# A change to a kernel

A Trainium2 kernel in raw Bass. Each change is traced through the code before it is run; then its result is given, and at the end why.

## The kernel

This version passes the check below. Parts that the changes do not touch are left out, as marked.

~~~python
import concourse.bass as bass
from concourse import mybir
from contextlib import ExitStack
F32 = mybir.dt.float32
BF16 = mybir.dt.bfloat16
I32 = mybir.dt.int32
ALU = mybir.AluOpType
ACT = mybir.ActivationFunctionType
AX = mybir.AxisListType
P = 128
B, T, D = 4, 1024, 256
N = B * T
KD = D // P
CH = 512
NCH = N // CH
TT = CH // P
H16, HD16 = 16, 16
H64, HD64 = 4, 64
CAUSAL_W = 0.7
META_W = (0.9 - 0.8) / 0.2 * 0.3
# ... lines 21 to 23 left out
class Steps:
    def __init__(self, sem, names, passed):
        self.passed = passed
        self.sem, self.names, self.n, self.at = sem, list(names), len(names), 0
        self.index = {x: k for k, x in enumerate(self.names)}
    def start(self, eng):
        eng.sem_inc(self.sem, self.n)
    def value(self, i, name, back=0):
        return (i + (1 - back)) * self.n + (self.index[name] + 1)
    def wait(self, eng, i, name, back=0, alone=False):
        eng.wait_ge(self.sem, self.value(i, name, back))
        if alone:
            apart(eng, self.passed)
    def done(self, ins, name):
        self.turn(name)
        return ins.then_inc(self.sem, 1)
# ... lines 40 to 45 left out
class Count:
    def __init__(self, sem):
        self.sem, self.base = sem, 0
    def wait(self, eng, value):
        eng.wait_ge(self.sem, self.base + value)
    def up(self, ins, by=1):
        return ins.then_inc(self.sem, by)
    def start(self, eng, by):
        eng.sem_inc(self.sem, by)
class Moves:
    def __init__(self, sem, n=1, credit=1):
        self.sem, self.n, self.credit = sem, n, credit
    def start(self, eng):
        eng.sem_inc(self.sem, 16 * self.n)
    def wait(self, eng, i, back=0):
        eng.wait_ge(self.sem, (i + (1 + self.credit - back)) * (16 * self.n))
    def done(self, dma):
        return dma.then_inc(self.sem, 16)
class Stage:
    def __init__(self, nc, ctx, name, passed):
        self.nc, self.ctx, self.name = nc, ctx, name
        self.passed = passed
    def sb(self, name, shape, dt=F32):
        return self.ctx.enter_context(self.nc.sbuf_tensor(f"{self.name}_{name}", shape, dt))
    def ps(self, name, shape, dt=F32):
        return self.ctx.enter_context(self.nc.psum_tensor(f"{self.name}_{name}", shape, dt))
    def sem(self, name):
        return self.ctx.enter_context(self.nc.semaphore(f"{self.name}_{name}"))
    def steps(self, name, names):
        return Steps(self.sem(name), names, self.passed)
    def moves(self, name, n=1, credit=1):
        return Moves(self.sem(name), n, credit)
    def block(self):
        return self.ctx.enter_context(self.nc.Block())
def rows(w):
    return w.rearrange("(k p) n -> p k n", p=P)
def column(v):
    return v.rearrange("(k p) -> p k", p=P)
# ... lines 84 to 87 left out
def load_all(eng, pairs, sem):
    for dst, src in pairs:
        eng.dma_start(dst, src, allow_slow_non_contiguous=True).then_inc(sem, 16)
    return 16 * len(pairs)
def fill_identity(nc, pool, ident, made, before=0):
    nc.gpsimd.memset(ident, 0.0).then_inc(made, 1)
    pool.wait_ge(made, before + 1)
    nc.gpsimd.affine_select(out=ident, in_=ident, compare_op=ALU.not_equal, fill=1.0, base=0,
                            pattern=[[-1, P]], channel_multiplier=1).then_inc(made, 1)
def split_exactly(nc, dve, steps, i, job, full, rest, parts):
    last = full
    for c, part in enumerate(parts):
        steps.done(nc.vector.tensor_copy(part, last), (*job, "part", c))
        if c + 1 < len(parts):
            steps.wait(dve, i, (*job, "part", c))
            steps.done(nc.vector.tensor_tensor(rest, last, part, ALU.subtract), (*job, "rest", c))
            steps.wait(dve, i, (*job, "rest", c))
            last = rest
def split_names(job, parts):
    names = []
    for c in range(parts):
        names.append((*job, "part", c))
        if c + 1 < parts:
            names.append((*job, "rest", c))
    return names
def project_hidden(nc, io, scr):
# ... lines 114 to 129 stand in the diff
        BANKS = 7
        bank = [st.ps(f"bank{i}", [P, CH]) for i in range(BANKS)]
        modps = st.ps("modps", [P, KD])
# ... lines 133 to 135 left out
        dve_names = []
        for job in jobs:
            dve_names += [job] * (job[1] not in on_act)
            dve_names += split_names(job, PARTS[job[1]]) if job[1] in PARTS else []
        mm = st.steps("mm", jobs)
        act_s = st.steps("act", [x for x in jobs if x[1] in on_act])
# ... lines 142 to 148 stand in the diff
        weights = [(w["q"][:], rows(io["L0_attn_Wq"])), (w["k"][:], rows(io["L0_attn_Wk"])), (w["mod"][:], rows(io["cg_W16"])),
                   (w["q2"][:], rows(ca)[:, :, 0:D]), (w["k2"][:], rows(ca)[:, :, D:2 * D]),
                   (wv[:, :, 0:D], rows(io["L0_attn_Wv"])), (wv[:, :, D:2 * D], rows(ca)[:, :, 2 * D:3 * D]),
# ... lines 152 to 159 left out
        def _(sp):
# ... lines 161 to 163 left out
            with sp.Fori(0, NCH // 2) as i:
                for j in range(2):
                    here = slice(j * CH, (j + 1) * CH)
                    for kind, n in PARTS.items():
                        for m in range(KD):
# ... lines 169 to 184 stand in the diff
            for m in range(KD):
                nc.tensor.matmul(modps[:, m:m + 1], am[:, m * P:(m + 1) * P], cons[:, :], start=True, stop=True)\
                    .then_inc(s_modps, 1)
            mm.start(pe)
            with pe.Fori(0, NCH // 2) as i:
                for n, job in enumerate(jobs):
# ... lines 191 to 193 left out
                    before, back = bank_before(jobs, BANKS, n)
                    emptied(before).wait(pe, i, before, back)
# ... lines 196 to 203 left out
        def _(act):
            act.wait_ge(s_modb, 2)
            act_s.start(act)
            with act.Fori(0, NCH // 2) as i:
                for n, job in enumerate(jobs):
                    j, kind, m = job
                    if kind not in on_act:
                        continue
                    mm.wait(act, i, job)
# ... lines 213 to 222 stand in the diff
        @block.vector
        def _(dve):
# ... lines 225 to 228 left out
            nc.vector.tensor_tensor(modb[:], modb[:], modps[:], ALU.add).then_inc(s_modb, 1)
            dve_s.start(dve)
# ... lines 231 to 237 stand in the diff
                    if kind == "q":
                        mm.wait(dve, i, job)
                        act_s.wait(dve, i, (j, "mod", m))
# ... lines 241 to 252 left out
        def _(pool):
            with pool.Fori(0, NCH // 2) as i:
                for j in range(2):
                    mm.wait(pool, i, (j, *LAST), back=1)
                    loaded[j].done(pool.dma_start(xT[j][:], rows(io["hT"])[:, :, bass.ts(i * 2 + j, CH)]))
def attention(nc, passed, counts, name, hd, q, k, parts_q, parts_k, v, out):
    SL, KT, HALF = 4, T // P, T // CH
    heads = N * D // T // hd
    GROUPS = heads // SL
    wide = hd == 64
    unit = 1 if wide else SL
    SHIFT = 64 if wide else 96
    NSH = 1 if wide else 2
    NLOAD = 7 if wide else 13
    SCALE = float(hd) ** -0.5
    with ExitStack() as ctx:
        st = Stage(nc, ctx, name, passed)
        dt = F32 if wide else BF16
        qs = [st.sb(f"q{s}", [SHIFT + NSH, T], dt) for s in range(SL)]
        ks = [st.sb(f"k{s}", [SHIFT + NSH, T], dt) for s in range(SL)]
# ... lines 273 to 275 left out
        VC = 96 if wide else 32
        vs = [st.sb(f"v{s}", [P, KT, VC]) for s in range(SL)]
        ident = st.sb("ident", [P, P], dt)
        probs = [st.sb(f"probs{s}", [P, T]) for s in range(4)]
        mx = st.sb("mx", [P, KT, HALF])
        mxr = st.sb("mxr", [P, KT])
        shift = [st.sb(f"shift{s}", [P, KT, NSH], dt) for s in range(2)]
        got = st.sb("got", [P, T])
        inv = st.sb("inv", [P, T])
        res = st.sb("res", [P, T])
        sc = [st.ps(f"scores{s}", [P, T]) for s in range(2)]
        sm = [st.ps(f"maxima{s}", [P, CH]) for s in range(HALF)]
        acc = st.ps("acc", [P, T])
        c = counts
        s_made, s_set, s_load = c["made"], c["set"], [c[f"load{s}"] for s in range(SL)]
        s_sm, s_red, s_fold, s_shift = c["maxima_scored"], c["reduced"], c["folded"], c["shift_ready"]
        s_mt, s_mtc = c["shift_turned"], c["shift_placed"]
        s_sc, s_exp, s_pv = c["scored"], c["exped"], c["values_done"]
        s_got, s_norm, s_nrm, s_st = c["got"], c["normed"], c["inverted"], c["stored"]
        block = st.block()
# ... lines 296 to 333 left out
            def store(g, j):
                u = g * (SL // unit) + j // unit
                s_norm.wait(sp, u + 2)
                if wide:
                    sp.dma_start(out[bass.ds(u * hd, hd), :], res[0:hd, :]).then_inc(s_st.sem, 16)
                else:
                    for x in range(SL):
                        for h in range(HALF):
                            at, cols = narrow_place(x, h)
                            sp.dma_start(out[bass.ds(u * (SL * hd) + x * hd, hd), h * CH:(h + 1) * CH], res[at:at + hd, cols]).then_inc(s_st.sem, 16)
# ... lines 344 to 381 left out
            def turn_shift(g, j):
                s_shift.wait(pe, g * SL + (j + 1))
                for h in range(HALF):
                    for t in range(KT // HALF):
                        last = nc.tensor.matmul(sm[h][SHIFT:SHIFT + NSH, t * P:(t + 1) * P],
                                                shift[j % 2][:, h * (KT // HALF) + t, :], ident[:], start=True, stop=True)
                    last.then_inc(s_mt.sem, 1)
# ... lines 389 to 430 left out
            def place_shift(g, j):
                s = j % SL
                for h in range(HALF):
                    s_mt.wait(act, g * (SL * HALF) + (j * HALF + h + 1))
                    nc.scalar.activation(qs[s][SHIFT:SHIFT + NSH, h * CH:(h + 1) * CH], sm[h][SHIFT:SHIFT + NSH, :],
                                         ACT.Copy).then_inc(s_mtc.sem, 1)
# ... lines 437 to 456 left out
        def _(dve):
# ... lines 458 to 461 left out
            PIECE = T // KT
# ... lines 463 to 512 left out
        def _(pool):
            fill_identity(nc, pool, ident[:], s_made.sem, s_made.base)
            s_norm.start(pool, 1)
            r = 64 if wide else P
            with pool.Fori(0, heads // unit) as u:
                s_nrm.wait(pool, u * (KT + 1) + (KT + 1))
                s_st.wait(pool, u * (16 * NST) + 16 * NST)
                nc.gpsimd.tensor_tensor(res[0:r, :], got[0:r, :], inv[0:r, :], ALU.mult).then_inc(s_norm.sem, 1)
        units = heads // unit
        added = {"made": 2, "set": 1, "maxima_scored": heads * KT * HALF, "reduced": heads * KT * HALF,
                 "folded": heads * (FOLD - 1), "shift_ready": heads, "shift_turned": heads * HALF, "shift_placed": heads * HALF,
                 "scored": heads * KT, "exped": heads * KT + EXP0, "values_done": heads * KT + PV0, "got": units + 1,
                 "normed": units + 1, "inverted": (KT + 1) * units, "stored": 16 * NST * (units + 1)}
        for x, n in added.items():
# ... lines 527 to 532 stand in the diff
    return {x: Count(ctx.enter_context(nc.semaphore("attention_" + x))) for x in names}
# ... lines 534 to 540 stand in the diff
        plain = [st.sb(f"plain{j}", [P, KD, CH]) for j in range(2)]
# ... lines 542 to 550 stand in the diff
        kinds = [(x, m) for x in ("mix", "q", "k") for m in range(KD)] + [("v", t) for t in range(TT)]
        jobs = [(j, *x) for j in range(2) for x in kinds]
# ... lines 553 to 566 stand in the diff
        weights = [(w["mix"][:], rows(io["L0_attn_ca_Wout"])), (w["q"][:], rows(win)[:, :, 0:D]), (w["k"][:], rows(win)[:, :, D:2 * D]),
                   (w["v"][:], rows(win)[:, :, 2 * D:3 * D]), (bias["mix"][:], column(io["L0_attn_ca_bout"])),
# ... lines 569 to 572 left out
        def _(sp):
# ... lines 574 to 576 left out
            with sp.Fori(0, B) as i:
                for j in range(2):
# ... lines 579 to 597 stand in the diff
                for j in range(2):
                    here = slice(j * CH, (j + 1) * CH)
                    dve_s.wait(pool, i, (j, "mix", KD - 1), back=1)
                    loaded[j].done(pool.dma_start(causal[j][:], rows(scr["ctx2"][bass.ds(i * D, D), here])))
                    loaded[j].done(pool.dma_start(plain[j][:], rows(scr["ctx1"][bass.ds(i * D, D), here])))
        @block.tensor
        def _(pe):
            pe.wait_ge(s_w, 16 * len(weights))
            mm.start(pe)
            with pe.Fori(0, B) as i:
                for n, job in enumerate(jobs):
# ... lines 609 to 613 left out
                    before, back = bank_before(jobs, BANKS, n)
# ... lines 615 to 624 left out
        def _(act):
            act.wait_ge(s_b, 1)
            act_s.start(act)
            with act.Fori(0, B) as i:
                for n, job in enumerate(jobs):
                    j, kind, m = job
                    if kind == "v":
                        continue
                    mm.wait(act, i, job)
                    if kind == "mix":
# ... lines 635 to 644 stand in the diff
            dve.wait_ge(s_w, 16 * len(weights))
            nc.vector.tensor_scalar(b_scaled[:], bias["mix"][:], CAUSAL_W, None, ALU.mult).then_inc(s_b, 1)
            dve_s.start(dve)
            with dve.Fori(0, B) as i:
                for n, job in enumerate(jobs):
                    j, kind, m = job
                    if kind == "mix":
                        act_s.wait(dve, i, job)
                        if m == 0:
                            loaded[j].wait(dve, i)
                            stored["mix"].wait(dve, 2 * i + j, back=1)
# ... lines 656 to 658 left out
                    elif kind == "v":
                        if m == 0:
# ... lines 661 to 671 stand in the diff
def norm_start(nc, dve, dve_s, i, j, y, stats, mv, var, tiles=TT, summed=True):
    for t in range(tiles):
# ... lines 674 to 676 left out
    for t in range(tiles):
        dve_s.wait(dve, i, (j, "stats", t), alone=True)
# ... lines 679 to 681 left out
def norm_end(nc, dve, dve_s, act_s, i, j, y, mv, std, inv, out, tiles=TT):
# ... lines 683 to 688 left out
def meta_output(nc, io, scr):
    with ExitStack() as ctx:
        st = Stage(nc, ctx, "close", scr["passed"])
        w = {x: st.sb("w_" + x, [P, KD, D]) for x in ("mix", "out")}
        b_mix, b_scaled, b_out = st.sb("b_mix", [P, KD]), st.sb("b_scaled", [P, KD]), st.sb("b_out", [P, D])
        ident = st.sb("ident", [P, P])
        plain = [st.sb(f"plain{j}", [P, KD, CH]) for j in range(2)]
        meta = [st.sb(f"meta{j}", [P, KD, CH]) for j in range(2)]
# ... lines 697 to 703 left out
        var, std, inv = st.sb("var", [P, TT]), st.sb("std", [P, TT]), st.sb("inv", [P, TT])
        BANKS = 8
        bank = [st.ps(f"bank{i}", [P, CH]) for i in range(BANKS)]
# ... lines 707 to 709 left out
        act_names, dve_names = [], []
# ... lines 711 to 713 left out
        act_s, dve_s = st.steps("act", act_names), st.steps("dve", dve_names)
        pool_s = st.steps("pool", [(j, t) for j in range(2) for t in range(TT)])
        taken = lambda job: (dve_s, (job[0], "summed", job[2])) if job[1] == "out" else (act_s, job)
        loaded = [st.moves(f"loaded{j}", 3, credit=0) for j in range(2)]
        stored, storedT = st.moves("stored"), st.moves("storedT")
        s_w, s_b, s_made = st.sem("weights"), st.sem("bias"), st.sem("made")
        block = st.block()
# ... lines 721 to 827 left out
def experts_top2(nc, io, scr):
    E = 8
    NONE = 3e38
    with ExitStack() as ctx:
        st = Stage(nc, ctx, "top2", scr["passed"])
        wg, wu, wd = (st.sb(n, [P, E, KD, D]) for n in ("wg", "wu", "wd"))
        wr, br = st.sb("wr", [P, KD, E]), st.sb("br", [P, E])
        first = st.sb("first", [P, E])
        ident = st.sb("ident", [P, P])
        xT = [st.sb(f"xT{j}", [P, KD, CH]) for j in range(2)]
        x = [st.sb(f"x{j}", [P, TT, D]) for j in range(2)]
        logit, eq, rank, sel1, sel2, rest = (st.sb(n, [P, TT, E]) for n in ("logit", "eq", "rank", "sel1", "sel2", "rest"))
# ... lines 840 to 846 left out
        var, std, inv = st.sb("var", [P, TT]), st.sb("std", [P, TT]), st.sb("inv", [P, TT])
        bank = [st.ps(f"bank{i}", [P, CH]) for i in range(8)]
# ... lines 849 to 859 left out
        act_names, dve_names = [], []
# ... lines 861 to 869 left out
        mm, act_s, dve_s = st.steps("mm", jobs), st.steps("act", act_names), st.steps("dve", dve_names)
# ... lines 871 to 879 left out
        loaded = [st.moves(f"loaded{j}", 2, credit=0) for j in range(2)]
        stored, storedT = st.moves("stored"), st.moves("storedT")
        s_w, s_made = st.sem("weights"), st.sem("made")
        block = st.block()
# ... lines 884 to 900 left out
        def _(pool):
            fill_identity(nc, pool, ident[:], s_made)
            nc.gpsimd.iota(first[:], pattern=[[-1, E]], base=E, channel_multiplier=0, allow_small_or_imprecise_dtypes=True).then_inc(s_made, 1)
            with pool.Fori(0, NCH // 2) as i:
                for j in range(2):
                    chunk = bass.ts(i * 2 + j, CH)
                    mm.wait(pool, i, (j, "g", E - 1, KD - 1), back=1)
                    mm.wait(pool, i, (j, "u", E - 1, KD - 1), back=1)
                    loaded[j].done(pool.dma_start(xT[j][:], rows(scr["x1T"])[:, :, chunk]))
                    dve_s.wait(pool, i, (j, "acc", 0, TT - 1), back=1)
                    loaded[j].done(pool.dma_start(x[j][:], scr["x1"][chunk, :].rearrange("(t p) n -> p t n", p=P)))
# ... lines 912 to 997 left out
                    step("rest", V.scalar_tensor_tensor(rest[:], sel1[:], -NONE, logit[:], ALU.mult, ALU.add))
# ... lines 999 to 1028 left out
HP = H16 // HH
# ... lines 1030 to 1036 left out
def memory_projections(nc, io, scr):
    with ExitStack() as ctx:
        st = Stage(nc, ctx, "mproj", scr["passed"])
        wq, wkv = st.sb("wq", [P, KD, D]), st.sb("wkv", [P, KD, 2 * D])
        ident = st.sb("ident", [P, P])
# ... lines 1042 to 1046 left out
        length2, length, bounded, inv = (st.sb(n, [P, TT * H16]) for n in ("length2", "length", "bounded", "inv"))
        A = st.sb("A", [P, HH, SUB, HP, SUB])
        S = st.sb("S", [P, HH, SUB, HP * HD16])
# ... lines 1050 to 1052 left out
        bank = [st.ps(f"bank{i}", [P, CH]) for i in range(8)]
# ... lines 1054 to 1070 left out
        dve_names = []
# ... lines 1072 to 1078 left out
        act_s, dve_s = st.steps("act", act_names), st.steps("dve", dve_names)
        pool_s = st.steps("pool", [("far", n) for n in range(len(far))] + [(x, i) for i in range(SUB - 1, 0, -1) for x in ("share", "rows")])
        PARTS = ((0, 0, HP), (1, 0, HP // 2), (1, HP // 2, HP))
        loaded = st.moves("loaded", credit=0)
        stored = {x: st.moves("stored_" + x, HH if x in ("v", "s") else 1) for x in ("q", "v", "kT", "s")}
        s_w, s_made, s_alpha = st.sem("weights"), st.sem("made"), st.sem("alpha")
        block = st.block()
# ... lines 1086 to 1123 left out
        by_token = lambda out, i: out[:, 0:HP * i * HD16].rearrange("p (h j e) -> p h j e", h=HP, e=HD16)
# ... lines 1125 to 1257 left out
    G = nc.gpsimd
    G.memset(blocks, 1.0).then_inc(made, 1)
    pool.wait_ge(made, before + 1)
    G.affine_select(out=blocks, in_=blocks, compare_op=ALU.is_ge, fill=0.0, base=0, pattern=[[-HD16, HP]], channel_multiplier=1).then_inc(made, 1)
    pool.wait_ge(made, before + 2)
    G.affine_select(out=blocks, in_=blocks, compare_op=ALU.is_ge, fill=0.0, base=HD16 - 1, pattern=[[HD16, HP]], channel_multiplier=-1).then_inc(made, 1)
def memory_steps(nc, io, scr):
    SPC = C64 // SUB
    W = 32
    with ExitStack() as ctx:
        st = Stage(nc, ctx, "steps", scr["passed"])
# ... lines 1269 to 1281 left out
        s_w, s_made, s_gate, s_zero = st.sem("raw"), st.sem("made"), st.sem("gates"), st.sem("zeroed")
        steps = [(j, u) for j in range(2) for u in range(SPC)]
        before = lambda j, u: (steps[steps.index((j, u)) - 1], (j, u) == (0, 0))
        mm = st.steps("mm", [(*s, x, h) for s in steps for x, h in (("Y", 0), ("N", 1), ("N", 0), ("Y", 1))])
        dve_names = []
# ... lines 1287 to 1289 left out
        dve_s = st.steps("dve", dve_names)
        pool_s = st.steps("pool", ["v0", "v1"])
        act_s = st.steps("act", ["kT0", "kT1"])
        ROWS, KEYS = 2 * B, HH
        loaded = [st.moves(f"loaded{j}", ROWS + KEYS) for j in range(2)]
        stored = [st.moves(f"stored{j}") for j in range(2)]
        block = st.block()
# ... lines 1297 to 1321 left out
        def _(pool):
            fill_blocks(nc, pool, blocks[:], s_made, 0)
            pool.wait_ge(s_gate, 3)
            nc.gpsimd.tensor_scalar(beta_row[:].rearrange("p (h d) -> p h d", d=HD16), beta[:].unsqueeze(2).broadcast_to([P, H16, HD16]),
                                    2.0, None, ALU.mult).then_inc(s_gate, 1)
            pool.wait_ge(s_gate, 4)
            pool_s.start(pool)
            with pool.Fori(0, NC64 // 2) as i:
                for j in range(2):
                    loaded[j].wait(pool, i)
                    pool_s.done(nc.gpsimd.tensor_tensor(v[j][:], v[j][:], beta_row[:].unsqueeze(1).broadcast_to([P, SPC, D]), ALU.mult), f"v{j}")
        @block.scalar
        def _(act):
            act.wait_ge(s_w, 32)
            nc.scalar.activation(gates[:], raw[:], ACT.Sigmoid).then_inc(s_gate, 1)
            nc.scalar.activation(beta[:], beta[:], ACT.Sigmoid).then_inc(s_gate, 1)
            act.wait_ge(s_gate, 3)
            act_s.start(act)
            with act.Fori(0, NC64 // 2) as i:
                for j in range(2):
                    loaded[j].wait(act, i)
                    for half in range(HH):
                        last = nc.scalar.mul(kT[j][:, half], kT[j][:, half], gates[:, half:half + 1])
                    act_s.done(last, f"kT{j}")
# ... lines 1346 to 1371 left out
        def _(dve):
            V = nc.vector
# ... lines 1374 to 1409 left out
def chunk_attention(nc, io, scr):
    J = 4
    MEM_W = 0.1
    SCALE = float(HD16) ** -0.5
    NEG = -3e38
    PAIRS = H16 // 2
    with ExitStack() as ctx:
        st = Stage(nc, ctx, "chunk", scr["passed"])
        wo = st.sb("wo", [P, KD, D])
        ident = st.sb("ident", [P, P])
        blocks = st.sb("blocks", [P, HP])
        blocksm = st.sb("blocksm", [P, HP])
        causal = st.sb("causal", [P, C64])
# ... lines 1423 to 1431 left out
        s1, s2, probs = (two(n, [P, H16, C64]) for n in ("s1", "s2", "probs"))
        normed = each("pnorm", [P, H16, C64])
        mx, sums, rec = (two(n, [P, H16]) for n in ("mx", "sums", "rec"))
# ... lines 1435 to 1439 left out
        var, std, inv = st.sb("var", [P, J]), st.sb("std", [P, J]), st.sb("inv", [P, J])
        scores = st.ps("scores", [P, H16, C64])
# ... lines 1442 to 1451 left out
        alone = lambda x: [(j, x) for j in range(J)]
        pe_order = order(["scores", "mem"], []) + order(["turn"], ["ctx", "out"]) + alone("newT")
        act_order = order(["mem"], ["probs"]) + order(["probsT"], ["ctxT"]) + [(0, "sqrt")] + alone("newT")
        first, later = ("s1", "mx", "s2"), ("sums", "rec", "normed")
        mm, act_s = st.steps("mm", pe_order), st.steps("act", act_order)
        dve_s = st.steps("dve", order(first, later) + [(0, "summed", j) for j in range(J)] + norm_names(0, J))
        pool_s = st.steps("pool", order(["kexp", "mexp"], []))
        NL = 5 + 4
        loaded = [st.moves(f"loaded{j}", NL, credit=1) for j in range(J)]
# ... lines 1461 to 1604 left out
        def _(dve):
            V = nc.vector
# ... lines 1607 to 1645 left out
NE = 16
FE = 4 * D
FS = 2 * D
CAP = N * 2 // NE
CT = CAP // P
NT = N // P
def shared_expert_and_choice(nc, io, scr):
    F = NT * NE
    VALS = 5
# ... lines 1655 to 2041 left out
def final_norm(nc, io, scr):
    with ExitStack() as ctx:
# ... lines 2044 to 2047 left out
        var, std, inv = st.sb("var", [P, TT]), st.sb("std", [P, TT]), st.sb("inv", [P, TT])
# ... lines 2049 to 2053 left out
        by_token = lambda a, i, j: a[bass.ts(2 * i + j, CH), :].rearrange("(t p) n -> p t n", p=P)
        @block.sync
        def _(sp):
            for s in loaded:
                s.start(sp)
            with sp.Fori(0, NCH // 2) as i:
                for j in range(2):
                    dve_s.wait(sp, i, (j, "normed", TT - 1), back=1)
                    loaded[j].done(sp.dma_start(y[j][:], by_token(scr["acc"], i, j)))
        @block.scalar
        def _(act):
# ... lines 2065 to 2067 left out
            with act.Fori(0, NCH // 2) as i:
                for j in range(2):
                    dve_s.wait(act, i, (j, "eps"))
                    act_s.done(nc.scalar.activation(std[:], var[:], ACT.Sqrt), (j, "sqrt"))
                    dve_s.wait(act, i, (j, "normed", TT - 1))
                    stored[j].done(act.dma_start(by_token(io["out"], i, j), new[j][:]))
            for s in stored:
                s.wait(act, NCH // 2 - 1)
        @block.vector
        def _(dve):
            dve_s.start(dve)
            with dve.Fori(0, NCH // 2) as i:
                for j in range(2):
                    loaded[j].wait(dve, i)
                    norm_start(nc, dve, dve_s, i, j, y[j], stats, mv, var, summed=False)
                    stored[j].wait(dve, i, back=1)
                    norm_end(nc, dve, dve_s, act_s, i, j, y[j], mv, std, inv, new[j])
def build(nc, io):
# ... lines 2086 to 2096 stand in the diff
    ctx = ExitStack()
    passed, counts = ctx.enter_context(nc.semaphore("passed")), attention_counts(nc, ctx)
# ... lines 2099 to 2107 stand in the diff
    memory_steps(nc, io, scr)
    chunk_attention(nc, io, scr)
# ... lines 2110 to 2140 left out
~~~

## The check

Each version is built for the chip and then run in the instruction-level simulator with its race detector on. The run must end, and the outputs must be finite and agree with the reference within bounds. A version can fail by a data race, a semaphore race, a deadlock, NaN or inf, wrong values, a read of memory that it has not written, or a refusal by the build. The simulator fills memory that was never written with NaN and refuses most reads of bytes that still belong to an earlier tile. The race detector takes semaphore waits and drains, with what follows from them, as order. Queue order serves between TensorE's matmuls and transposes, except in the row-tile case below; on another engine it does not order a compute instruction's write after an earlier compute instruction's read, whatever the distance. It also counts as data races, when nothing orders them, two engines on one PSUM bank and 32-partition quadrant, reads included; two matmuls from different row tiles of one tiling mode into one bank and quadrant; and two Pool instructions in which different Q7 cores both read or both write the same 16 partitions, the cores being counted from each operand's start partition. A wait on an engine's compute instruction covers its earlier compute instructions. Most reads of SBUF or PSUM bytes last written under another tensor's name are refused, padding included.

## Change 1, to the kernel above

~~~diff
--- before.py
+++ after.py
@@ -114,16 +114,18 @@
     with ExitStack() as ctx:
         st = Stage(nc, ctx, "proj", scr["passed"])
         T_KINDS = ("mod", "q", "k", "q2", "k2")
-        PARTS = {"q": 3, "k": 3, "q2": 2, "k2": 2}
+        PARTS = {"q": 3, "k": 3}
+        WHOLE = ("q2", "k2")
         w = {x: st.sb("w_" + x, [P, KD, D]) for x in T_KINDS}
         wv = st.sb("wv", [P, KD, 2 * D])
-        bias = {x: st.sb("b_" + x, [P, KD]) for x in PARTS}
+        bias = {x: st.sb("b_" + x, [P, KD]) for x in (*PARTS, *WHOLE)}
         bv = st.sb("bv", [P, 2 * D])
         am, cons = st.sb("am", [16, D]), st.sb("cons", [16, 1])
         cgb, amb, modb = st.sb("cgb", [P, KD]), st.sb("amb", [P, KD]), st.sb("modb", [P, KD])
         xT = [st.sb(f"xT{j}", [P, KD, CH]) for j in range(2)]
         mod = st.sb("mod", [P, KD, CH])
         full = {x: st.sb(x + "_full", [P, KD, CH]) for x in PARTS}
+        whole = {x: [st.sb(f"{x}_whole{j}", [P, KD, CH]) for j in range(2)] for x in WHOLE}
         part = {x: st.sb(x + "_part", [P, KD, n, CH], BF16) for x, n in PARTS.items()}
         rest = st.sb("rest", [P, CH])
         v = st.sb("v", [P, TT, 2 * D])
@@ -142,7 +144,8 @@
         dve_s = st.steps("dve", dve_names)
         emptied = lambda job: act_s if job[1] in on_act else dve_s
         loaded = [st.moves(f"loaded{j}", credit=0) for j in range(2)]
-        stored = {x: st.moves(f"stored_{x}", n) for x, n in {"q": KD, "k": KD, "q2": KD + 1, "k2": KD + 1, "v": 2 * TT}.items()}
+        stored = {x: st.moves(f"stored_{x}", n) for x, n in {"q": KD, "k": KD, "v": 2 * TT}.items()}
+        stored |= {(x, j): st.moves(f"stored_{x}{j}") for x in WHOLE for j in range(2)}
         s_w, s_modps, s_modb = st.sem("weights"), st.sem("modps"), st.sem("modb")
         block = st.block()
         ca, cab = io["L0_attn_ca_Win"], io["L0_attn_ca_bin"]
@@ -169,16 +172,17 @@
                             dve_s.wait(sp, i, split_names((j, kind, m), n)[-1])
                             stored[kind].done(sp.dma_start(
                                 scr[kind + "_part"][:, bass.ds(i * D + m * P, P), here].rearrange("c p n -> p c n"), part[kind][:, m]))
-                        if n == 2:
-                            stored[kind].done(sp.dma_start(rows(scr[kind][bass.ds(i * D, D), here]), full[kind][:]))
+                    for kind in WHOLE:
+                        act_s.wait(sp, i, (j, kind, KD - 1))
+                        stored[kind, j].done(sp.dma_start(rows(scr[kind][bass.ds(i * D, D), here]), whole[kind][j][:]))
                     dve_s.wait(sp, i, (j, *LAST))
                     for t in range(TT):
-                        for dst, cols in ((scr["v"], slice(0, D)), (scr["v2"], slice(D, 2 * D))):
-                            stored["v"].done(sp.dma_start(
-                                dst[bass.ds(i * 4, 4), j * CH + t * P:j * CH + (t + 1) * P, :].rearrange("g p c -> p g c"),
-                                v[:, t, cols].rearrange("p (g c) -> p g c", c=64)))
-            for s in stored.values():
-                s.wait(sp, NCH - 1)
+                        stored["v"].done(sp.dma_start(
+                            scr["v"][bass.ds(i * 4, 4), j * CH + t * P:j * CH + (t + 1) * P, :].rearrange("g p c -> p g c"),
+                            v[:, t, 0:D].rearrange("p (g c) -> p g c", c=64)))
+                        stored["v"].done(sp.dma_start(scr["v2"][bass.ds(i * T + j * CH + t * P, P), :], v[:, t, D:2 * D]))
+            for x, s in stored.items():
+                s.wait(sp, NCH - 1 if x in (*PARTS, "v") else NCH // 2 - 1)
         @block.tensor
         def _(pe):
             pe.wait_ge(s_w, 16 * len(weights))
@@ -213,10 +217,13 @@
                     if kind == "mod":
                         dve_s.wait(act, i, (1 - j, "q", m), back=1 - j)
                         ins = nc.scalar.activation(mod[:, m, :], bank[n % BANKS][:], ACT.Sigmoid, bias=modb[:, m:m + 1])
+                    elif kind in WHOLE:
+                        if m == 0:
+                            stored[kind, j].wait(act, i, back=1)
+                        ins = nc.scalar.activation(whole[kind][j][:, m, :], bank[n % BANKS][:], ACT.Identity,
+                                                   bias=bias[kind][:, m:m + 1])
                     else:
                         dve_s.wait(act, i, split_names((1 - j, kind, m), PARTS[kind])[-1], back=1 - j)
-                        if kind != "k" and m == 0:
-                            stored[kind].wait(act, 2 * i + j, back=1)
                         ins = nc.scalar.activation(full[kind][:, m, :], bank[n % BANKS][:], ACT.Identity,
                                                    bias=bias[kind][:, m:m + 1])
                     act_s.done(ins, job)
@@ -231,7 +238,7 @@
             with dve.Fori(0, NCH // 2) as i:
                 for n, job in enumerate(jobs):
                     j, kind, m = job
-                    if kind == "mod":
+                    if kind == "mod" or kind in WHOLE:
                         continue
                     if m == 0:
                         stored[kind].wait(dve, 2 * i + j, back=1)
@@ -527,6 +534,232 @@
             counts[x].base += n
         for x in s_load:
             x.base += 16 * NLOAD * GROUPS
+def pair_attention(nc, scr, name, q, k, v, out):
+    PAIRS, KT, HALF = B * 2, T // P, 2
+    HALVES = PAIRS * HALF
+    UNITS = HALVES * KT
+    AHEAD = 12
+    SCALE = HD64 ** -0.5
+    heads = ((0, slice(0, 64)), (1, slice(64, 128)))
+    with ExitStack() as ctx:
+        st = Stage(nc, ctx, name, scr["passed"])
+        SLOTS = 3
+        qs = [st.sb(f"q{s}", [P, T]) for s in range(SLOTS)]
+        ks = [st.sb(f"k{s}", [P, T]) for s in range(SLOTS)]
+        vs = [st.sb(f"v{s}", [P, KT, P]) for s in range(SLOTS)]
+        ident = st.sb("ident", [P, P], BF16)
+        ones, ones16 = st.sb("ones", [P, 64]), st.sb("ones16", [P, P], BF16)
+        NPROBS = 4
+        probs = [st.sb(f"probs{s}", [P, 2, CH]) for s in range(NPROBS)]
+        mx = [st.sb(f"mx{s}", [P, TT, 2, 2]) for s in range(2)]
+        least = [st.sb(f"least{s}", [P, TT, 2]) for s in range(2)]
+        shift = [st.sb(f"shift{s}", [P, TT, P], BF16) for s in range(2)]
+        shiftT = [st.sb(f"shiftT{s}", [P, CH], BF16) for s in range(2)]
+        total = [st.sb(f"total{s}", [P, 2, CH]) for s in range(2)]
+        got, sums, inv = st.sb("got", [P, CH]), st.sb("sums", [P, CH]), st.sb("inv", [P, CH])
+        res = [st.sb(f"res{s}", [P, CH]) for s in range(2)]
+        sm = st.ps("maxima", [P, 2, CH])
+        sc = [st.ps(f"scores{s}", [P, 2, CH]) for s in range(2)]
+        acc, aux = st.ps("acc", [P, CH]), st.ps("aux", [P, CH])
+        s_made, s_set = st.sem("made"), st.sem("set")
+        s_load = [st.sem(f"load{s}") for s in range(SLOTS)]
+        s_max, s_red, s_low, s_shift = st.sem("maxima_scored"), st.sem("reduced"), st.sem("lowest"), st.sem("shift_ready")
+        s_turn, s_placed = st.sem("shift_turned"), st.sem("shift_placed")
+        s_sc, s_exp, s_val = st.sem("scored"), st.sem("exped"), st.sem("values_done")
+        s_add, s_tot, s_sum = st.sem("probs_added"), st.sem("totalled"), st.sem("sums_out")
+        s_got, s_inv, s_res, s_st = st.sem("acc_out"), st.sem("inverted"), st.sem("normed"), st.sem("stored")
+        block = st.block()
+        NL = 3
+        PIECES = 4
+        unit = lambda u: (u // 16, u // KT, u // KT % HALF, u % KT)
+        def loaded(eng, p):
+            eng.wait_ge(s_load[p % SLOTS], (p // SLOTS + 1) * 16 * NL)
+        def store(sp, g):
+            sp.wait_ge(s_res, g + 1)
+            sp.dma_start(out[g // 2 * P:(g // 2 + 1) * P, g % 2 * CH:(g % 2 + 1) * CH], res[g % 2][:]).then_inc(s_st, 16)
+        @block.sync
+        def _(sp):
+            for p in range(PAIRS):
+                s, r = p % SLOTS, slice(p * P, (p + 1) * P)
+                if p >= SLOTS:
+                    sp.wait_ge(s_val, (p - SLOTS + 1) * 16)
+                sp.dma_start(qs[s][:], q[r, :]).then_inc(s_load[s], 16)
+                sp.dma_start(ks[s][:], k[r, :]).then_inc(s_load[s], 16)
+                sp.dma_start(vs[s][:], v[p // 2 * T:(p // 2 + 1) * T, p % 2 * P:(p % 2 + 1) * P].rearrange("(t p) c -> p t c", p=P)).then_inc(s_load[s], 16)
+                if p >= SLOTS:
+                    for g in (2 * (p - SLOTS), 2 * (p - SLOTS) + 1):
+                        store(sp, g)
+            for g in range(2 * (PAIRS - SLOTS), HALVES):
+                store(sp, g)
+            sp.wait_ge(s_st, 16 * HALVES)
+        @block.tensor
+        def _(pe):
+            def maxima(m):
+                p, g, h, x = unit(m)
+                s, t, half = p % SLOTS, h * TT + x // 2, x % 2
+                if m % 16 == 0:
+                    loaded(pe, p)
+                if m:
+                    pe.wait_ge(s_red, m)
+                for a, r in heads:
+                    last = nc.tensor.matmul(sm[:, a, :], qs[s][r, t * P:(t + 1) * P], ks[s][r, half * CH:(half + 1) * CH], start=True, stop=True)
+                last.then_inc(s_max, 1)
+            def turn_shift(g):
+                pe.wait_ge(s_shift, g + 1)
+                if g >= 1:
+                    pe.wait_ge(s_placed, g)
+                if g >= 2:
+                    pe.wait_ge(s_sum, g - 1)
+                for t in range(TT):
+                    last = nc.tensor.matmul(aux[:, t * P:(t + 1) * P], shift[g % 2][:, t, :], ident[:], start=True, stop=True)
+                last.then_inc(s_turn, 1)
+            def scores(u):
+                p, g, h, t = unit(u)
+                s, cols = p % SLOTS, slice(h * CH, (h + 1) * CH)
+                if u >= 2:
+                    pe.wait_ge(s_exp, u - 1)
+                for a, r in heads:
+                    nc.tensor.matmul(sc[u % 2][:, a, :], ks[s][r, t * P:(t + 1) * P], qs[s][r, cols], start=True, stop=False)
+                if t == 0:
+                    pe.wait_ge(s_placed, g + 1)
+                for a, r in heads:
+                    last = nc.tensor.matmul(sc[u % 2][:, a, :], ones16[r, :], shiftT[g % 2][r, :], start=False, stop=True)
+                last.then_inc(s_sc, 1)
+            def values(u):
+                p, g, h, t = unit(u)
+                pe.wait_ge(s_exp, u + 1)
+                if t == 0 and g:
+                    pe.wait_ge(s_got, g)
+                for a, r in heads:
+                    last = nc.tensor.matmul(acc[r, :], vs[p % SLOTS][:, t, r], probs[u % NPROBS][:, a, :], start=(t == 0), stop=(t == KT - 1))
+                last.then_inc(s_val, 1)
+            def sum_keys(g):
+                pe.wait_ge(s_add, (g + 1) * (KT - 1))
+                pe.wait_ge(s_placed, min(g + 2, HALVES))
+                if g:
+                    pe.wait_ge(s_sum, g)
+                for a, r in heads:
+                    last = nc.tensor.matmul(aux[r, :], ones[:], total[g % 2][:, a, :], start=True, stop=True)
+                last.then_inc(s_tot, 1)
+            pe.wait_ge(s_made, 2)
+            pe.wait_ge(s_set, 1)
+            for m in range(AHEAD):
+                maxima(m)
+                if m == 9:
+                    turn_shift(0)
+            for u in range(UNITS):
+                g, t = u // KT, u % KT
+                scores(u)
+                if u + AHEAD < UNITS:
+                    maxima(u + AHEAD)
+                if u:
+                    values(u - 1)
+                if t == 2 and g:
+                    sum_keys(g - 1)
+                if t == 5 and g + 1 < HALVES:
+                    turn_shift(g + 1)
+            values(UNITS - 1)
+            sum_keys(HALVES - 1)
+        @block.scalar
+        def _(act):
+            def place_shift(g):
+                act.wait_ge(s_turn, g + 1)
+                if g >= 2:
+                    act.wait_ge(s_sc, (g - 1) * KT)
+                nc.scalar.activation(shiftT[g % 2][:], aux[:], ACT.Copy).then_inc(s_placed, 1)
+            def sums_out(g):
+                act.wait_ge(s_tot, g + 1)
+                if g:
+                    act.wait_ge(s_inv, g * PIECES)
+                nc.scalar.activation(sums[:], aux[:], ACT.Copy).then_inc(s_sum, 1)
+            def acc_out(g):
+                act.wait_ge(s_val, (g + 1) * KT)
+                if g:
+                    act.wait_ge(s_res, g)
+                nc.scalar.activation(got[:], acc[:], ACT.Copy).then_inc(s_got, 1)
+            place_shift(0)
+            for u in range(UNITS):
+                g, t = u // KT, u % KT
+                act.wait_ge(s_sc, u + 1)
+                if u >= NPROBS:
+                    act.wait_ge(s_val, u - NPROBS + 1)
+                    before = u - NPROBS
+                    act.wait_ge(s_add, before // KT * (KT - 1) + max(before % KT, 1))
+                nc.scalar.activation(probs[u % NPROBS][:], sc[u % 2][:], ACT.Exp, scale=SCALE).then_inc(s_exp, 1)
+                if t == 0 and g:
+                    acc_out(g - 1)
+                if t == 2 and g:
+                    sums_out(g - 1)
+                if t == 5 and g + 1 < HALVES:
+                    place_shift(g + 1)
+            acc_out(HALVES - 1)
+            sums_out(HALVES - 1)
+        @block.vector
+        def _(dve):
+            V = nc.vector
+            for s in range(2):
+                V.memset(shift[s][:], 0.0)
+            V.memset(ones[:], 1.0)
+            V.memset(ones16[:], 1.0).then_inc(s_set, 1)
+            dve.wait_ge(s_set, 1)
+            def reduce(m):
+                g, x = m // KT, m % KT
+                dve.wait_ge(s_max, m + 1)
+                V.tensor_reduce(mx[g % 2][:, x // 2, :, x % 2], sm[:], AX.X, ALU.max).then_inc(s_red, 1)
+            def make_shift(g):
+                dve.wait_ge(s_red, (g + 1) * KT)
+                if g >= 2:
+                    dve.wait_ge(s_turn, g - 1)
+                to = shift[g % 2][:].rearrange("p t (a c) -> p t a c", a=2)
+                V.tensor_reduce(to[:, :, :, 0], mx[g % 2][:], AX.X, ALU.max, negate=True)
+                V.tensor_reduce(least[g % 2][:], mx[g % 2][:], AX.X, ALU.max, negate=True).then_inc(s_low, 1)
+                dve.wait_ge(s_low, g + 1)
+                V.tensor_tensor(to[:, :, :, 1], least[g % 2][:], to[:, :, :, 0], ALU.subtract).then_inc(s_shift, 1)
+            def invert(g, piece):
+                if piece == 0:
+                    dve.wait_ge(s_sum, g + 1)
+                    if g:
+                        dve.wait_ge(s_res, g)
+                cols = slice(piece * P, (piece + 1) * P)
+                V.reciprocal(inv[:, cols], sums[:, cols]).then_inc(s_inv, 1)
+            for m in range(AHEAD):
+                reduce(m)
+                if m % KT == KT - 1:
+                    make_shift(m // KT)
+            for u in range(UNITS):
+                g, t = u // KT, u % KT
+                m = u + AHEAD
+                if m < UNITS:
+                    reduce(m)
+                    if m % KT == KT - 1:
+                        make_shift(m // KT)
+                if t >= 3 and t < 3 + PIECES and g:
+                    invert(g - 1, t - 3)
+            for piece in range(PIECES):
+                invert(HALVES - 1, piece)
+        @block.gpsimd
+        def _(pool):
+            G = nc.gpsimd
+            fill_identity(nc, pool, ident[:], s_made)
+            def norm(g):
+                pool.wait_ge(s_inv, (g + 1) * PIECES)
+                pool.wait_ge(s_got, g + 1)
+                if g >= 2:
+                    pool.wait_ge(s_st, 16 * (g - 1))
+                G.tensor_tensor(res[g % 2][:], got[:], inv[:], ALU.mult).then_inc(s_res, 1)
+            for u in range(UNITS):
+                g, t = u // KT, u % KT
+                pool.wait_ge(s_exp, u + 1)
+                if t == 1:
+                    if g >= 2:
+                        pool.wait_ge(s_tot, g - 1)
+                    G.tensor_tensor(total[g % 2][:], probs[(u - 1) % NPROBS][:], probs[u % NPROBS][:], ALU.add).then_inc(s_add, 1)
+                elif t:
+                    pool.wait_ge(s_add, g * (KT - 1) + t - 1)
+                    G.tensor_tensor(total[g % 2][:], total[g % 2][:], probs[u % NPROBS][:], ALU.add).then_inc(s_add, 1)
+                if t == KT - 1 and g:
+                    norm(g - 1)
+            norm(HALVES - 1)
 def attention_counts(nc, ctx):
     names = ("made", "set", "load0", "load1", "load2", "load3", "maxima_scored", "reduced", "folded", "shift_ready", "shift_turned",
              "shift_placed", "scored", "exped", "values_done", "got", "normed", "inverted", "stored")
@@ -534,7 +767,7 @@
 def mix_and_project(nc, io, scr):
     with ExitStack() as ctx:
         st = Stage(nc, ctx, "mix", scr["passed"])
-        PARTS = {"q": 2, "k": 2}
+        WHOLE = ("q", "k")
         w = {x: st.sb("w_" + x, [P, KD, D]) for x in ("mix", "q", "k", "v")}
         bias = {x: st.sb("b_" + x, [P, KD]) for x in ("mix", "q", "k")}
         bv, b_scaled = st.sb("bv", [P, D]), st.sb("b_scaled", [P, KD])
@@ -542,9 +775,7 @@
         causal = [st.sb(f"causal{j}", [P, KD, CH]) for j in range(2)]
         share = st.sb("share", [P, KD, CH])
         mixed = [st.sb(f"mixed{j}", [P, KD, CH]) for j in range(2)]
-        full = {x: st.sb(x + "_full", [P, KD, CH]) for x in PARTS}
-        part = {x: st.sb(x + "_part", [P, KD, 2, CH], BF16) for x in PARTS}
-        rest = st.sb("rest", [P, CH])
+        whole = {x: [st.sb(f"{x}_whole{j}", [P, KD, CH]) for j in range(2)] for x in WHOLE}
         v = st.sb("v", [P, TT, D])
         BANKS = 8
         bank = [st.ps(f"bank{i}", [P, CH]) for i in range(BANKS)]
@@ -553,14 +784,13 @@
         dve_names = []
         for j, kind, m in jobs:
             dve_names += [(j, kind, m)] * (kind in ("mix", "v"))
-            dve_names += split_names((j, kind, m), 2) if kind in PARTS else []
         mm = st.steps("mm", jobs)
         act_s = st.steps("act", [x for x in jobs if x[1] != "v"])
         dve_s = st.steps("dve", dve_names)
         emptied = lambda job: dve_s if job[1] == "v" else act_s
         loaded = [st.moves(f"loaded{j}", 2, credit=0) for j in range(2)]
-        stored = {"q": st.moves("stored_q", KD + 1), "k": st.moves("stored_k", KD + 1), "v": st.moves("stored_v", TT),
-                  "mix": st.moves("stored_mix", 1)}
+        stored = {"v": st.moves("stored_v"), "mix": st.moves("stored_mix", 1)}
+        stored |= {(x, j): st.moves(f"stored_{x}{j}") for x in WHOLE for j in range(2)}
         s_w, s_b = st.sem("weights"), st.sem("bias")
         block = st.block()
         win, bin_ = io["L0_attn_mc_Win"], io["L0_attn_mc_bin"]
@@ -579,19 +809,13 @@
                     here = slice(j * CH, (j + 1) * CH)
                     dve_s.wait(sp, i, (j, "mix", KD - 1), alone=True)
                     stored["mix"].done(sp.dma_start(rows(scr["mixed"][bass.ds(i * D, D), here]), mixed[j][:]))
-                    for kind in PARTS:
-                        for m in range(KD):
-                            dve_s.wait(sp, i, split_names((j, kind, m), 2)[-1], alone=True)
-                            stored[kind].done(sp.dma_start(
-                                scr[kind + "3_part"][:, bass.ds(i * D + m * P, P), here].rearrange("c p n -> p c n"), part[kind][:, m]))
-                        stored[kind].done(sp.dma_start(rows(scr[kind + "3"][bass.ds(i * D, D), here]), full[kind][:]))
+                    for kind in WHOLE:
+                        act_s.wait(sp, i, (j, kind, KD - 1), alone=True)
+                        stored[kind, j].done(sp.dma_start(rows(scr[kind + "3"][bass.ds(i * D, D), here]), whole[kind][j][:]))
                     dve_s.wait(sp, i, (j, *LAST), alone=True)
-                    for t in range(TT):
-                        stored["v"].done(sp.dma_start(
-                            scr["v3"][bass.ds(i * 4, 4), j * CH + t * P:j * CH + (t + 1) * P, :].rearrange("g p c -> p g c"),
-                            v[:, t, :].rearrange("p (g c) -> p g c", c=64)))
-            for s in stored.values():
-                s.wait(sp, NCH - 1)
+                    stored["v"].done(sp.dma_start(scr["v3"][bass.ds(i * T + j * CH, CH), :].rearrange("(t p) n -> p t n", p=P), v[:]))
+            for x, s in stored.items():
+                s.wait(sp, NCH - 1 if x in ("v", "mix") else NCH // 2 - 1)
         @block.gpsimd
         def _(pool):
             with pool.Fori(0, B) as i:
@@ -635,10 +859,9 @@
                         dve_s.wait(act, i, (1 - j, "mix", m), back=1 - j)
                         ins = nc.scalar.activation(share[:, m, :], bank[n % BANKS][:], ACT.Identity, bias=b_scaled[:, m:m + 1], scale=CAUSAL_W)
                     else:
-                        dve_s.wait(act, i, split_names((1 - j, kind, m), 2)[-1], back=1 - j)
                         if m == 0:
-                            stored[kind].wait(act, 2 * i + j, back=1)
-                        ins = nc.scalar.activation(full[kind][:, m, :], bank[n % BANKS][:], ACT.Identity, bias=bias[kind][:, m:m + 1])
+                            stored[kind, j].wait(act, i, back=1)
+                        ins = nc.scalar.activation(whole[kind][j][:, m, :], bank[n % BANKS][:], ACT.Identity, bias=bias[kind][:, m:m + 1])
                     act_s.done(ins, job)
         @block.vector
         def _(dve):
@@ -661,11 +884,6 @@
                             stored["v"].wait(dve, 2 * i + j, back=1)
                         mm.wait(dve, i, job)
                         dve_s.done(nc.vector.tensor_tensor(v[:, m, :], bank[n % BANKS][:, 0:D], bv[:], ALU.add), job)
-                    else:
-                        if m == 0:
-                            stored[kind].wait(dve, 2 * i + j, back=1)
-                        act_s.wait(dve, i, job)
-                        split_exactly(nc, dve, dve_s, i, job, full[kind][:, m, :], rest[:], [part[kind][:, m, c, :] for c in range(2)])
 def norm_names(j, tiles=TT):
     return [(j, "stats", t) for t in range(tiles)] + [(j, "aggr", t) for t in range(tiles)] + [(j, "eps"), (j, "inverse")]\
         + [(j, "normed", t) for t in range(tiles)]
@@ -2086,11 +2304,11 @@
     def d(name, shape, dt=F32):
         return nc.dram_tensor("scratch_" + name, shape, dt, kind="Internal").ap()
     by_head, by_feature, by_token, values = (B * D, T), (D, N), (N, D), (B * H64, T, HD64)
-    scr = {n + "_part": d(n + "_part", (c, *by_head), BF16) for n, c in (("q", 3), ("k", 3), ("q2", 2), ("k2", 2), ("q3", 2), ("k3", 2))}
+    scr = {n + "_part": d(n + "_part", (c, *by_head), BF16) for n, c in (("q", 3), ("k", 3))}
     scr |= {n: d(n, by_head) for n in ("q2", "k2", "q3", "k3", "ctx1", "ctx2", "ctx3", "mixed")}
-    scr |= {n: d(n, values) for n in ("v", "v2", "v3")}
+    scr |= {"v": d("v", values)}
     scr |= {n: d(n, by_feature) for n in ("x1T", "x2T", "x3T", "q4T")}
-    scr |= {n: d(n, by_token) for n in ("x1", "x2", "x3", "v4", "s4", "acc")}
+    scr |= {n: d(n, by_token) for n in ("x1", "x2", "x3", "v2", "v3", "v4", "s4", "acc")}
     scr |= {n: d(n, by_feature) for n in ("kT",)}
     scr |= {"M": d("M", (NC64, P, B * HH * HD16))}
     scr |= {"idx": d("idx", (P, NE, CT), I32), "wts": d("wts", (P, NE, CT))}
@@ -2099,9 +2317,9 @@
     scr["passed"] = passed
     project_hidden(nc, io, scr)
     attention(nc, passed, counts, "modulated", HD16, None, None, scr["q_part"], scr["k_part"], scr["v"], scr["ctx1"])
-    attention(nc, passed, counts, "causal", HD64, scr["q2"], scr["k2"], scr["q2_part"], scr["k2_part"], scr["v2"], scr["ctx2"])
+    pair_attention(nc, scr, "causal", scr["q2"], scr["k2"], scr["v2"], scr["ctx2"])
     mix_and_project(nc, io, scr)
-    attention(nc, passed, counts, "meta", HD64, scr["q3"], scr["k3"], scr["q3_part"], scr["k3_part"], scr["v3"], scr["ctx3"])
+    pair_attention(nc, scr, "meta", scr["q3"], scr["k3"], scr["v3"], scr["ctx3"])
     meta_output(nc, io, scr)
     experts_top2(nc, io, scr)
     memory_projections(nc, io, scr)
~~~

### Trace

1. The diff, hunk by hunk.
 - `project_hidden`: q2/k2 leave `PARTS` and go to `whole[kind][j]`. The semaphores become `stored_q20`, `stored_q21`, `stored_k20` and `stored_k21`. SP stores them after an `act_s` wait, v2 is stored by token, and the final waits change.
 - ACT waits on `stored[kind, j]`; DVE skips `WHOLE`.
 - New `pair_attention`: SBUF slots, PSUM `sm`, two `sc`, `acc`, `aux`, and about twenty semaphores.
 - `mix_and_project`: the splits are gone, `whole` is added, and v3 is one DMA per chunk.
 - `build`: scratch shapes change, and two attention calls are replaced.

2. Projection stores. ACT waits `stored[kind, j].wait(act, i, back=1)`, which is 16*(i+1), with a credit of 16. At i=0 the credit meets it; at i=2 two stores must have landed; at the end SP waits (3+2)*16 = 80 = 16 + 4*16. Each semaphore has one DMA in flight. `stored["v"]` still gets 8 DMAs per chunk, matching `2 * TT`. The `start` lines and `on_act` are left out, so nothing is rested on them. Here `full` of k is guarded by its split wait, and it is no longer stored.

3. Mix. Does removing the DVE splits expose `mixed[j]`, which PE reads? DVE still runs the v jobs, and `mm.wait(dve, i, job)` on the last v job covers all earlier PE reads of that chunk before the next trip. `stored["mix"]` waits (2i+j+1)*16, that is, for every earlier store and not only the store two back. v3 issues one DMA per chunk and its count n is 1; NCH-1 = 7 gives 9*16 = 144 = 16 + 8*16. `whole` has the same arithmetic as step 2. The shapes [P,2,512] and [P,4,256] agree.

4. Space in `pair_attention`. PSUM: `sm` 2 banks, `sc` 4, `acc` 1, `aux` 1, so 8 banks. SBUF is roughly 75 KiB, far below the limit.

5. Operands. `maxima` and `scores` use K=64 at rows 0 or 64. Bank a of `sm` and of `sc` always receives row tile a, with `ones16[r]` on the same rows, so no two row tiles share a bank. `acc` and `aux` use K=128, with outputs at partitions 0 and 64, and `start` clears bits per quadrant, as the Trainium skill's PSUM page says of zero regions; head 1 leaves the bits of head 0 alone. Pool touches only SBUF. Matmul dtypes pair F32 with F32 and BF16 with BF16.

6. Values. `shift` columns 0 and 1 of each 64 hold bf16(-max) and its remainder, with the rest zeroed by memset under `s_set`. After turning, `ones16[r]` sums the 64 rows, giving score minus max to about 16 bits. `probs` rows are keys, and `vs[..][:, t, r]` gives the 64 features on partitions r. Row p*128 of q is batch p//2, matching `v[p // 2 * T:...]`. The values are sound.

7. PE/ACT/DVE handshakes. `sm`: `maxima(m)` waits `s_red >= m`. `sc`: `scores(u)` waits `s_exp >= u-1`, so exp(u-2) is out. `acc`: `values(8g)` waits `s_got >= g`. `aux`: `sum_keys(g-1)` at t=2 waits `s_placed >= g+1`, `sums_out(g-1)` follows, then `turn_shift(g+1)` at t=5 waits `s_sum >= g`. Each closes by its own line.

8. SBUF reuse. `probs`: for u=12, before=8, so `s_add >= 7+1`, the add at u=9 that reads both; `s_val >= 9` covers the matmul. `total`: t=1 waits `s_tot >= g-1`. `shift`: waits `s_turn >= g-1`; `mx` and `least` are covered through `s_low` and through `s_shift` to `s_turn`. `shiftT`: `s_sc >= (g-1)*8`. `inv`, `got` and `sums` wait on `s_res` or `s_inv` of the preceding half. `qs` slots at p=3 wait `s_val >= 16`, after all PE reads of pair 0.

9. Deadlock. Start: `turn_shift(0)` at m=9 needs `make_shift(0)` after reduce 7, available. `make_shift(g+1)` comes at u=8g+3, before t=5. SP at p=3 stores g=0 and 1, needing norm(1) at u=23, while load p=4 is needed at u=52. norm(2) at u=31 needs store 0, issued once `s_val >= 16` holds. The last trips: `values(127)`, `sum_keys(15)` with `min(17,16)`, and the pieces of invert(15), all reachable.

10. Load semaphores: one per slot, with three DMAs all awaited at 48*(k+1). The next load on that slot follows `s_val`, which follows the PE wait. That is ordered.

11. Store semaphore: `res` has two slots, but `s_st` is one. The lines are `sp.wait_ge(s_res, g + 1)` then the DMA with `.then_inc(s_st, 16)`, and in `norm`, `pool.wait_ge(s_st, 16 * (g - 1))`. Can another store's increments meet this wait? At norm(2) the wait is 16 and store 0 is meant. Store 1 needs only `s_res >= 2`; norm(1) waits on no store. SP issues stores 0 and 1 at p=3 without waiting for completion between them. Both can be in flight before Pool passes 16.

12. A middle trip: norm(4) waits 48, for stores 0 to 2. Store 3 needs norm(3), which waited only 32, so stores 2 and 3 are both outstanding and either can bring 48. Does the queue order them? The Trainium skill's DMA page states that completion is not FIFO per issuing engine and warns that two DMAs in flight sharing a semaphore let the later one's engine increments fill the earlier count. So the wait fails to identify store g-2, and `res[g % 2]` could be overwritten while it is being read. No other wait in `norm` (`s_inv`, `s_got`) follows from a store's completion.

13. Weighing. Steps 2 to 10 close. Step 11 leaves a wait on `s_st` that different, unordered DMA increments can meet, from the first `pair_attention` at g=2 on. The same fault implies a data race on `res`, but the semaphore ambiguity stands at the wait itself, before the write it fails to guard. The forecast is a semaphore race in the causal stage; a data race report on `res` is the nearest alternative.

Verdict before the run: it fails with a semaphore race (chance of passing: 14 in 100).

### Result

The version failed with a semaphore race.

~~~text
SemaphoreRace: Pool (I-5911) waits for semaphore $155 causal_stored >= 16, which can be met by SP (I-3027) (incremented it to 16) and also by SP (I-3029) (incremented it to 32): on hardware the wait may pass after either.
~~~

## Trying a fix

Step 11 found it: Pool's wait on `causal_stored >= 16` is norm(2)'s; SP I-3027 and I-3029 are stores 0 and 1, reaching 16 and 32. A repair must order each store after its predecessor's completion; one wait in `store` serves causal and meta, with no new semaphore.

~~~diff
--- before.py
+++ after.py
@@ -577,4 +577,6 @@
         def store(sp, g):
             sp.wait_ge(s_res, g + 1)
+            if g:
+                sp.wait_ge(s_st, 16 * g)
             sp.dma_start(out[g // 2 * P:(g // 2 + 1) * P, g % 2 * CH:(g % 2 + 1) * CH], res[g % 2][:]).then_inc(s_st, 16)
         @block.sync
~~~

Store g now starts only after stores 0 to g-1 have delivered 16 * g, so any increment beyond Pool's 16 * (g - 1) is ordered after those it counted. The two `res` slots remain, and norm(g) still needs only store g-2. The new wait depends on stores already issued, so it adds no deadlock cycle, and no semaphore or memory is added. The main risk is a fault in `mix_and_project` or the meta stage that this message hid. Chance of passing: 84 in 100.

The patched version stopped with an error in the simulator.

~~~text
RuntimeError: Attempt to update semaphore #133 choose_made but uncleared and last updated by proj_modps
~~~

### A second try, on top of the first

The first fault is gone; another now shows. `choose_made` received #133, still dirty from `proj_modps`: the numbers ran out. #133 and the first message's #155 fit one consecutive count: `proj_modb` #134, then 21 causal semaphores, #135 to #155. Each pair stage takes 21 new ones, where `attention` took none and used `counts` with bases; `(x, j)` stores add two more in `project_hidden` and two in `mix_and_project`. That is 46 extra. The repair has to return to the old demand. The 19 counts suffice if `s_tot` follows the two `s_made` increments and `s_low` the one of `s_set`, with their waits shifted. Both `WHOLE` stores of a slot can share one semaphore counting two transfers, since each new store follows a wait for all earlier ones.

~~~diff
--- before.py
+++ after.py
@@ -146,5 +146,5 @@
         loaded = [st.moves(f"loaded{j}", credit=0) for j in range(2)]
         stored = {x: st.moves(f"stored_{x}", n) for x, n in {"q": KD, "k": KD, "v": 2 * TT}.items()}
-        stored |= {(x, j): st.moves(f"stored_{x}{j}") for x in WHOLE for j in range(2)}
+        stored |= {j: st.moves(f"stored_whole{j}", len(WHOLE)) for j in range(2)}
         s_w, s_modps, s_modb = st.sem("weights"), st.sem("modps"), st.sem("modb")
         block = st.block()
@@ -175,5 +175,5 @@
                     for kind in WHOLE:
                         act_s.wait(sp, i, (j, kind, KD - 1))
-                        stored[kind, j].done(sp.dma_start(rows(scr[kind][bass.ds(i * D, D), here]), whole[kind][j][:]))
+                        stored[j].done(sp.dma_start(rows(scr[kind][bass.ds(i * D, D), here]), whole[kind][j][:]))
                     dve_s.wait(sp, i, (j, *LAST))
                     for t in range(TT):
@@ -220,5 +220,5 @@
                     elif kind in WHOLE:
                         if m == 0:
-                            stored[kind, j].wait(act, i, back=1)
+                            stored[j].wait(act, i, back=1)
                         ins = nc.scalar.activation(whole[kind][j][:, m, :], bank[n % BANKS][:], ACT.Identity,
                                                    bias=bias[kind][:, m:m + 1])
@@ -535,5 +535,14 @@
         for x in s_load:
             x.base += 16 * NLOAD * GROUPS
-def pair_attention(nc, scr, name, q, k, v, out):
+class Based:
+    def over(self, eng, bases):
+        self.eng, self.bases = eng, bases
+        return self
+    def wait_ge(self, sem, value):
+        base = next(b for s, b in self.bases if s is sem)
+        self.eng.wait_ge(sem, base + value)
+    def dma_start(self, dst, src):
+        return self.eng.dma_start(dst, src)
+def pair_attention(nc, scr, counts, name, q, k, v, out):
     PAIRS, KT, HALF = B * 2, T // P, 2
     HALVES = PAIRS * HALF
@@ -562,11 +571,13 @@
         sc = [st.ps(f"scores{s}", [P, 2, CH]) for s in range(2)]
         acc, aux = st.ps("acc", [P, CH]), st.ps("aux", [P, CH])
-        s_made, s_set = st.sem("made"), st.sem("set")
-        s_load = [st.sem(f"load{s}") for s in range(SLOTS)]
-        s_max, s_red, s_low, s_shift = st.sem("maxima_scored"), st.sem("reduced"), st.sem("lowest"), st.sem("shift_ready")
-        s_turn, s_placed = st.sem("shift_turned"), st.sem("shift_placed")
-        s_sc, s_exp, s_val = st.sem("scored"), st.sem("exped"), st.sem("values_done")
-        s_add, s_tot, s_sum = st.sem("probs_added"), st.sem("totalled"), st.sem("sums_out")
-        s_got, s_inv, s_res, s_st = st.sem("acc_out"), st.sem("inverted"), st.sem("normed"), st.sem("stored")
+        bases = [(c.sem, c.base) for c in counts.values()]
+        of = lambda x: counts[x].sem
+        s_made, s_set = of("made"), of("set")
+        s_load = [of(f"load{s}") for s in range(SLOTS)]
+        s_max, s_red, s_low, s_shift = of("maxima_scored"), of("reduced"), s_set, of("shift_ready")
+        s_turn, s_placed = of("shift_turned"), of("shift_placed")
+        s_sc, s_exp, s_val = of("scored"), of("exped"), of("values_done")
+        s_add, s_tot, s_sum = of("folded"), s_made, of("load3")
+        s_got, s_inv, s_res, s_st = of("got"), of("inverted"), of("normed"), of("stored")
         block = st.block()
         NL = 3
@@ -582,4 +593,5 @@
         @block.sync
         def _(sp):
+            sp = Based().over(sp, bases)
             for p in range(PAIRS):
                 s, r = p % SLOTS, slice(p * P, (p + 1) * P)
@@ -597,4 +609,5 @@
         @block.tensor
         def _(pe):
+            pe = Based().over(pe, bases)
             def maxima(m):
                 p, g, h, x = unit(m)
@@ -665,4 +678,5 @@
         @block.scalar
         def _(act):
+            act = Based().over(act, bases)
             def place_shift(g):
                 act.wait_ge(s_turn, g + 1)
@@ -671,5 +685,5 @@
                 nc.scalar.activation(shiftT[g % 2][:], aux[:], ACT.Copy).then_inc(s_placed, 1)
             def sums_out(g):
-                act.wait_ge(s_tot, g + 1)
+                act.wait_ge(s_tot, g + 3)
                 if g:
                     act.wait_ge(s_inv, g * PIECES)
@@ -702,4 +716,5 @@
             for s in range(2):
                 V.memset(shift[s][:], 0.0)
+            dve = Based().over(dve, bases)
             V.memset(ones[:], 1.0)
             V.memset(ones16[:], 1.0).then_inc(s_set, 1)
@@ -716,5 +731,5 @@
                 V.tensor_reduce(to[:, :, :, 0], mx[g % 2][:], AX.X, ALU.max, negate=True)
                 V.tensor_reduce(least[g % 2][:], mx[g % 2][:], AX.X, ALU.max, negate=True).then_inc(s_low, 1)
-                dve.wait_ge(s_low, g + 1)
+                dve.wait_ge(s_low, g + 2)
                 V.tensor_tensor(to[:, :, :, 1], least[g % 2][:], to[:, :, :, 0], ALU.subtract).then_inc(s_shift, 1)
             def invert(g, piece):
@@ -743,4 +758,5 @@
         def _(pool):
             G = nc.gpsimd
+            pool = Based().over(pool, bases)
             fill_identity(nc, pool, ident[:], s_made)
             def norm(g):
@@ -755,5 +771,5 @@
                 if t == 1:
                     if g >= 2:
-                        pool.wait_ge(s_tot, g - 1)
+                        pool.wait_ge(s_tot, g + 1)
                     G.tensor_tensor(total[g % 2][:], probs[(u - 1) % NPROBS][:], probs[u % NPROBS][:], ALU.add).then_inc(s_add, 1)
                 elif t:
@@ -763,4 +779,12 @@
                     norm(g - 1)
             norm(HALVES - 1)
+        added = {"made": 2 + HALVES, "set": 1 + HALVES, "load3": HALVES, "maxima_scored": UNITS, "reduced": UNITS,
+                 "folded": HALVES * (KT - 1), "shift_ready": HALVES, "shift_turned": HALVES, "shift_placed": HALVES,
+                 "scored": UNITS, "exped": UNITS, "values_done": UNITS, "got": HALVES, "normed": HALVES,
+                 "inverted": HALVES * PIECES, "stored": 16 * HALVES}
+        for s in range(SLOTS):
+            added[f"load{s}"] = 16 * NL * len(range(s, PAIRS, SLOTS))
+        for x, n in added.items():
+            counts[x].base += n
 def attention_counts(nc, ctx):
     names = ("made", "set", "load0", "load1", "load2", "load3", "maxima_scored", "reduced", "folded", "shift_ready", "shift_turned",
@@ -793,5 +817,5 @@
         loaded = [st.moves(f"loaded{j}", 2, credit=0) for j in range(2)]
         stored = {"v": st.moves("stored_v"), "mix": st.moves("stored_mix", 1)}
-        stored |= {(x, j): st.moves(f"stored_{x}{j}") for x in WHOLE for j in range(2)}
+        stored |= {j: st.moves(f"stored_whole{j}", len(WHOLE)) for j in range(2)}
         s_w, s_b = st.sem("weights"), st.sem("bias")
         block = st.block()
@@ -814,5 +838,5 @@
                     for kind in WHOLE:
                         act_s.wait(sp, i, (j, kind, KD - 1), alone=True)
-                        stored[kind, j].done(sp.dma_start(rows(scr[kind + "3"][bass.ds(i * D, D), here]), whole[kind][j][:]))
+                        stored[j].done(sp.dma_start(rows(scr[kind + "3"][bass.ds(i * D, D), here]), whole[kind][j][:]))
                     dve_s.wait(sp, i, (j, *LAST), alone=True)
                     stored["v"].done(sp.dma_start(scr["v3"][bass.ds(i * T + j * CH, CH), :].rearrange("(t p) n -> p t n", p=P), v[:]))
@@ -863,5 +887,5 @@
                     else:
                         if m == 0:
-                            stored[kind, j].wait(act, i, back=1)
+                            stored[j].wait(act, i, back=1)
                         ins = nc.scalar.activation(whole[kind][j][:, m, :], bank[n % BANKS][:], ACT.Identity, bias=bias[kind][:, m:m + 1])
                     act_s.done(ins, job)
@@ -2320,7 +2344,7 @@
     project_hidden(nc, io, scr)
     attention(nc, passed, counts, "modulated", HD16, None, None, scr["q_part"], scr["k_part"], scr["v"], scr["ctx1"])
-    pair_attention(nc, scr, "causal", scr["q2"], scr["k2"], scr["v2"], scr["ctx2"])
+    pair_attention(nc, scr, counts, "causal", scr["q2"], scr["k2"], scr["v2"], scr["ctx2"])
     mix_and_project(nc, io, scr)
-    pair_attention(nc, scr, "meta", scr["q3"], scr["k3"], scr["v3"], scr["ctx3"])
+    pair_attention(nc, scr, counts, "meta", scr["q3"], scr["k3"], scr["v3"], scr["ctx3"])
     meta_output(nc, io, scr)
     experts_top2(nc, io, scr)
~~~

The pair stages now allocate no semaphores, and the projection and mix stages allocate 13 and 11 as in the passing kernel, so `choose_made` should get a clean number. Bases advance by every increment: `made` by 18, `set` by 17, the three load slots by 144, 144 and 96. Shared uses follow the waits they could meet. The risks are a left-out line that indexes `stored`, a base that the modulated stage leaves inexact, and faults in later stages. Chance of passing: 79 in 100.

The patched version passed the check.

The run confirms the combined patch (no chip run), not its hunks singly. It cures both faults but over-orders: stores of the two `res` slots no longer overlap. "A repair must order each store after its predecessor's completion" is false: one semaphore per slot suffices. Nor does each new store follow "a wait for all earlier ones", only for the slot's stores of earlier trips. "Has to return to the old demand" is unproven; sharing less might fit.

## Why change 1 failed

The deciding rule is that a count names a DMA only if any increment it does not count is ordered after the wait, or after the increments it does count. The race message applies it, and the DMA ordering rule named in step 12 supports it. Before the change, `res` was one tile, and Pool waited for every earlier store before writing it again.

The second rule is one of supply. The overview page of the Trainium skill gives 256 semaphores per NeuronCore, of which some are reserved, and a number handed out again must be clear. A stage may instead continue on a semaphore that it shares, if its waits add a base equal to all earlier increments. `attention` did so, with `counts[x].base += n`; that protected the later stages. The runs bear this out.

A chip would be exposed to the first fault: Pool could overwrite `res[0]` while store 0 still reads it (not run).

The trace in hindsight. The forecast named the right failure. Step 11 decided it, and step 12 added the DMA ordering rule and a middle trip: `norm(4)` waits 48 while stores 2 and 3 can both be out. The waits of 16 at g=2, 32 at g=3 and 48 at g=4 hold when recounted. Step 2 says that `full` of k is no longer stored, but the removed store ran only under `if n == 2`, and k has n = 3, so it was not stored before either. Nothing rests on that remark. Step 1 saw "about twenty semaphores" in `pair_attention`, but no step asked what they leave for later stages, which the first patch brought to light. The doubt in step 13 is settled as to which report comes first; a data race on `res` was not reported, and the patched version removes its cause as well. Step 2 left `start` and `on_act` open, and no message bears on them.

To carry over. When a result buffer becomes double-buffered and its stores share one semaphore, check whether the store of the other slot can be in flight at the reuse wait. If it can, and its increments are not ordered after the wait or after the increments it counts, the count does not say which store landed: use one semaphore per slot, order the stores, or let the reuse wait count every store issued so far. Count new semaphores over the whole kernel too, since a later stage can run out of clean ones.
